# A change to a kernel

A Trainium2 kernel in Tile for eight cores. Each change is traced through the code before it is run; then its result is given, and at the end why.

## The inputs

From the reference program:

~~~python
kernel_name = 'mk_cond_resid_d1_seqx_r2_6301cc'
_drawn_inputs = setup_float32
def setup_float32(seed: int=0):
    np.random.seed(seed)
    _w = jnp.asarray
    def _rec_inputs():
        import jax
        import jax.numpy as jnp
        _rk = jax.random.key(0)
        x = -0.0002928 + 1 * jax.random.normal(jax.random.fold_in(_rk, 1), (8, 512, 512), jnp.float32)
        _lenS = 512 - jax.random.randint(jax.random.fold_in(_rk, 7), (8,), 0, max(1, 512 // 4) + 1, jnp.int32)
        _lenS2 = 512 - jax.random.randint(jax.random.fold_in(_rk, 8), (8,), 0, max(1, 512 // 4) + 1, jnp.int32)
        cond_1024 = 0.0061147 + 1.02565 * jax.random.normal(jax.random.fold_in(_rk, 11), (8, 512), jnp.float32)
        return (x, cond_1024)
    x, cond_1024 = _rec_inputs()
    def _L0_cond_setup():
        import jax, jax.numpy as jnp
        import numpy as np
        D_MODEL = 512
        NUM_HEADS = 16
        HEAD_DIM = D_MODEL // NUM_HEADS
        def _split_heads(t):
            B, S, _ = t.shape
            return t.reshape(B, S, NUM_HEADS, HEAD_DIM).transpose(0, 2, 1, 3)
        key = jax.random.key(0)
        ks = jax.random.split(key, 8)
        B, S = (4, 512)
        scale = 1.0 / np.sqrt(D_MODEL)
        return {'x': jax.random.normal(ks[0], (B, S, D_MODEL), jnp.float32), 'tokens': jax.random.normal(ks[1], (B, 1, D_MODEL), jnp.float32), 'Wq': jax.random.normal(ks[2], (D_MODEL, D_MODEL), jnp.float32) * scale, 'bq': jnp.zeros((D_MODEL,), jnp.float32), 'Wk': jax.random.normal(ks[3], (D_MODEL, D_MODEL), jnp.float32) * scale, 'bk': jnp.zeros((D_MODEL,), jnp.float32), 'Wv': jax.random.normal(ks[4], (D_MODEL, D_MODEL), jnp.float32) * scale, 'bv': jnp.zeros((D_MODEL,), jnp.float32)}
    _L0_cond_all = _L0_cond_setup()
    _L0_cond_in = {k: v for k, v in _L0_cond_all.items() if k in ('Wq', 'bq', 'Wk', 'bk', 'Wv', 'bv')}
    del _L0_cond_all
    return {'x': x, 'cond_1024': cond_1024, 'L0_cond_Wq': _L0_cond_in['Wq'], 'L0_cond_bq': _L0_cond_in['bq'], 'L0_cond_Wk': _L0_cond_in['Wk'], 'L0_cond_bk': _L0_cond_in['bk'], 'L0_cond_Wv': _L0_cond_in['Wv'], 'L0_cond_bv': _L0_cond_in['bv']}
def setup_float32(seed=0):
    import zlib
    import numpy as np
    out = dict(_drawn_inputs(seed))
    spreads = {'L0_cond_bq': (0.0, 0.38), 'L0_cond_bk': (0.0, 0.8), 'L0_cond_bv': (0.0, 0.1)}
    factors = {}
    for name, (base, spread) in spreads.items():
        noise = np.random.default_rng([zlib.crc32(name.encode()), seed]).standard_normal(out[name].shape)
        drawn = base * np.exp(spread * noise) if base else spread * noise
        out[name] = jnp.asarray(drawn.astype(out[name].dtype))
    for name, factor in factors.items():
        out[name] = (out[name] * factor).astype(out[name].dtype)
    return out
def setup_inputs():
    return {k: jnp.asarray(v).astype(jnp.bfloat16) for k, v in setup_float32(0).items()}
~~~

## The kernel

This version passes the check below.

~~~python
import math
import concourse.bass as bass
from concourse import mybir
from concourse.libnrt import (
    PhysicalAddress,
    get_dma_mask_from_physical,
    logical_to_physical_core_id,
)
from concourse.masks import make_identity
BF = mybir.dt.bfloat16
F32 = mybir.dt.float32
ACT = mybir.ActivationFunctionType
ALU = mybir.AluOpType
ENG = mybir.EngineType
R = 8
S = 512
D = 512
H = 16
HD = 32
P = 128
NT = S // P
NG = 4
ARMS = 128
C2 = 2 * P
def input_shard_spec():
    return {}
def _peer(arm, rank):
    lg = arm.logical - arm.logical % 8 + rank
    phys = logical_to_physical_core_id(lg, node_id_4=arm.node_id_4, trn_type="TRN2")
    return PhysicalAddress.from_phys(phys, node_id=arm.node_id_4)
def _mask(arm, src, dst):
    return get_dma_mask_from_physical(_peer(arm, src).phys, _peer(arm, dst).phys)
def kernel(tc, ins, outs):
    nc = tc.nc
    x, cond = ins["x"], ins["cond_1024"]
    wq, wk, wv = ins["L0_cond_Wq"], ins["L0_cond_Wk"], ins["L0_cond_Wv"]
    bq, bv = ins["L0_cond_bq"], ins["L0_cond_bv"]
    ov = outs[0][:, :, :].rearrange("r (t p) d -> p t r d", p=P)
    scale = 1.0 / math.sqrt(HD)
    with (
        tc.sbuf_pool(name="const", bufs=1) as const,
        tc.sbuf_pool(name="work", bufs=3) as work,
        tc.sbuf_pool(name="probs", bufs=20) as probs,
        tc.psum_pool(name="ps_s", bufs=3) as ps_s,
        tc.psum_pool(name="ps_m", bufs=2) as ps_m,
    ):
        recv_a = [const.tile([P, R, 2, C2], BF, name=f"recv_a{k}") for k in range(2)]
        recv_b = [const.tile([P, R, C2], BF, name=f"recv_b{k}") for k in range(NT)]
        xT = [const.tile([P, NT, S // 2], BF, name=f"xT{k}") for k in range(2)]
        w0T = [const.tile([P, NT, P], BF, name=f"w0T{k}") for k in range(2)]
        wqT = const.tile([P, NT, D - P], BF, name="wqT")
        wkT = const.tile([P, NT, D - P], BF, name="wkT")
        wvT = const.tile([P, NT, D], BF, name="wvT")
        w0 = const.tile([P, 2, D], BF, name="w0")
        xs = const.tile([P, NT, D], BF, name="xs")
        bvb = const.tile([P, D], BF, name="bvb")
        xb = const.tile([P, NT, D], F32, name="xb")
        tT = const.tile([P, NT], BF, name="tT")
        bqT = const.tile([P, NT], BF, name="bqT")
        vsb = [const.tile([P, NT, H // 2, HD + 1], BF, name=f"vsb{c}") for c in range(2)]
        ident = const.tile([P, P], BF, name="ident")
        junk = const.tile([P, S], BF, name="junk")
        dummy = const.tile([P, 1], F32, name="dummy")
        def piece_a(q):
            return recv_a[q // 2][:, 0, q % 2]
        h = S // 2
        nc.vector.memset(dummy[:], 0.0)
        with tc.manual_schedule(engines={ENG.SP, ENG.Pool, ENG.Activation}):
            nc.sync.dma_start(w0[:, 1], wk[0:P, :])
            nc.scalar.dma_start(w0[:, 0], wq[0:P, :])
            make_identity(nc, ident[:])
            for arm in tc.SwitchCoreId([ENG.SP, ENG.Pool], n=ARMS):
                me = arm.logical % R
                nc.sync.dma_start_transpose(xT[0][:], x[me, 0:h])
                nc.sync.dma_start_transpose(xT[1][:], x[me, h:])
                nc.gpsimd.dma_start(
                    tT[:], cond[me].rearrange("(t p) -> p t", p=P), allow_slow_non_contiguous=True
                )
            nc.scalar.activation(dummy[:], dummy[:], ACT.Exp)
            nc.scalar.dma_start(bqT[:], bq[:].rearrange("(t p) -> p t", p=P), allow_slow_non_contiguous=True)
            nc.sync.dma_start_transpose(wkT[:], wk[P:D, :])
            nc.sync.dma_start_transpose(wqT[:], wq[P:D, :])
            nc.sync.dma_start_transpose(wvT[:], wv[:, :])
            for arm in tc.SwitchCoreId([ENG.SP], n=ARMS):
                nc.sync.dma_start(xs[:], x[arm.logical % R].rearrange("(t p) d -> p t d", p=P))
            nc.sync.dma_start(bvb[:], bv[:].partition_broadcast(P))
        nc.vector.memset(junk[:], 0.0)
        for c in range(2):
            nc.gpsimd.memset(vsb[c][:, :, :, HD : HD + 1], 1.0)
        for t in range(NT):
            nc.gpsimd.tensor_tensor(xb[:, t], xs[:, t], bvb[:], op=ALU.add)
        qT = [[const.tile([P, h], BF, name=f"qT{g}_{k}") for k in range(2)] for g in range(NG)]
        kT = [[const.tile([P, h], BF, name=f"kT{g}_{k}") for k in range(2)] for g in range(NG)]
        pts = {}
        def w_cols(n, g):
            if g == 0:
                return w0T[n]
            return (wqT, wkT)[n][:, :, (g - 1) * P : g * P]
        def proj(n, g, k, lo=0, hi=h):
            w = w_cols(n, g)
            ps = ps_m.tile([P, hi - lo], F32, name="ps", tag="m")
            for kt in range(NT):
                nc.tensor.matmul(ps[:], w[:, kt], xT[k][:, kt, lo:hi], start=kt == 0, stop=kt == NT - 1)
            if n:
                if g == 0 and k == 0:
                    nc.scalar.copy(kT[g][k][:], ps[:])
                else:
                    nc.vector.tensor_copy(kT[g][k][:], ps[:])
            else:
                nc.vector.tensor_scalar(qT[g][k][:, lo:hi], ps[:], qb[:, g : g + 1], None, op0=ALU.add)
        def proj_k(g):
            for k in range(2):
                proj(1, g, k)
        def proj_q(g):
            for k in range(2):
                proj(0, g, k)
        def bias_q(g0, g1):
            if g0 == 0:
                pb = ps_s.tile([P, 2, NT, P], F32, name="s")[:, 0, 0]
            else:
                pb = ps_m.tile([P, NG], F32, name="pb", tag="m")
            for g in range(g0, g1):
                w = w_cols(0, g)
                for kt in range(NT):
                    nc.tensor.matmul(pb[:, g : g + 1], w[:, kt], tT[:, kt : kt + 1], start=kt == 0, stop=kt == NT - 1)
            nc.vector.scalar_tensor_tensor(
                qb[:, g0:g1], bqT[:, g0:g1], 2.0, pb[:, g0:g1], op0=ALU.mult, op1=ALU.add
            )
        def proj_v(t, c):
            cs = slice(c * C2, (c + 1) * C2)
            ts = slice((t % 2) * P, (t % 2 + 1) * P)
            pv = ps_m.tile([P, C2], F32, name="pv", tag="m")
            for kt in range(NT):
                nc.tensor.matmul(pv[:], xT[t // 2][:, kt, ts], wvT[:, kt, cs], start=kt == 0, stop=kt == NT - 1)
            nc.vector.tensor_copy(vsb[c][:, t, :, 0:HD], pv[:].rearrange("p (h d) -> p h d", d=HD))
        def score_mms(i, s, kts):
            g, q = divmod(i, NT)
            for kt in kts:
                for hh in range(4):
                    r = slice(hh * HD, (hh + 1) * HD)
                    nc.tensor.matmul(
                        s[hh // 2][:, hh % 2, kt],
                        kT[g][kt // 2][r, (kt % 2) * P : (kt % 2 + 1) * P],
                        qT[g][q // 2][r, (q % 2) * P : (q % 2 + 1) * P],
                        start=True,
                        stop=True,
                        skip_group_check=True,
                    )
        def score_tiles(i):
            pts[i] = [probs.tile([P, 2, NT, P], BF, name="pt") for _ in range(2)]
            return [ps_s.tile([P, 2, NT, P], F32, name="s") for _ in range(2)]
        def scores(i):
            s = score_tiles(i)
            score_mms(i, s, range(NT))
            for j in range(2):
                nc.scalar.activation(pts[i][j][:], s[j][:], ACT.Exp, scale=scale)
        def weigh(i):
            g, q = divmod(i, NT)
            acc = ps_m.tile([P, 4, HD + 1], F32, name="acc", tag="m")
            for hh in range(4):
                for kt in range(NT):
                    nc.tensor.matmul(
                        acc[:, hh],
                        pts[i][hh // 2][:, hh % 2, kt],
                        vsb[g // 2][:, kt, 4 * (g % 2) + hh],
                        start=kt == 0,
                        stop=kt == NT - 1,
                        skip_group_check=True,
                    )
            rec = work.tile([P, 4, 1], F32, name="rec")
            nc.vector.reciprocal(rec[:], acc[:, :, HD : HD + 1])
            tmp = work.tile([P, 4, HD], F32, name="tmp")
            nc.vector.tensor_tensor(tmp[:], acc[:, :, 0:HD], rec[:].broadcast_to([P, 4, HD]), op=ALU.mult)
            dst = piece_a(q) if g < 2 else recv_b[q][:, 0]
            nc.vector.tensor_tensor(
                dst[:, (g % 2) * P : (g % 2 + 1) * P],
                tmp[:].rearrange("p h d -> p (h d)"),
                xb[:, q, g * P : (g + 1) * P],
                op=ALU.add,
            )
        qb = const.tile([P, NG], F32, name="qb")
        with tc.collective(replica_groups=[list(range(R))], shared_outs=[t[:] for t in recv_a + recv_b], sems=7) as cc:
            done = cc.sems[6]
            def exchange(slot, mine, slots, whole, stores):
                for arm in tc.SwitchCoreId([ENG.Pool, ENG.SP], n=ARMS):
                    me = arm.logical % R
                    if me:
                        to = _peer(arm, 0)
                        cc.remote_dma(
                            slots(me),
                            mine,
                            remote_sem=cc.sems[slot],
                            pid=to.pnc,
                            routing_id=to.rid,
                            dma_engine_mask=_mask(arm, me, 0),
                            local_sem=done,
                        )
                        cc.wait_inc(
                            done,
                            bin(_mask(arm, me, 0)).count("1"),
                            acquire_for_writing=[mine],
                            block_collective=slot == 5,
                        )
                    else:
                        if slot == 0:
                            cc.wait_entry_barrier(synchronizes=[t[:] for t in recv_a + recv_b])
                        n = sum(bin(_mask(arm, r, 0)).count("1") for r in range(1, R))
                        cc.wait_inc(cc.sems[slot], n, acquire=[whole])
                        for dst, src in stores:
                            nc.sync.dma_start(dst, src)
            def send_a(k):
                exchange(
                    k,
                    recv_a[k][:, 0].rearrange("p t c -> p (t c)"),
                    lambda r: recv_a[k][:, r].rearrange("p t c -> p (t c)"),
                    recv_a[k][:],
                    [(ov[:, 2 * k + t, :, 0:C2], recv_a[k][:, :, t]) for t in range(2)],
                )
            def send_b(q):
                exchange(2 + q, recv_b[q][:, 0], lambda r: recv_b[q][:, r], recv_b[q][:], [(ov[:, q, :, C2:D], recv_b[q][:])])
            with tc.manual_schedule(engines={ENG.PE, ENG.Activation}):
                warm = ps_m.tile([P, S], F32, name="warm", tag="m")
                def spin(n):
                    for _ in range(n):
                        nc.tensor.matmul(warm[:], junk[:, 0:P], junk[:], start=True, stop=True)
                spin(5)
                for n in (1, 0):
                    tp = ps_s.tile([P, 2, NT, P], BF, name="s")
                    for kt in range(NT):
                        nc.tensor.transpose(tp[:, 0, kt], w0[:, n, kt * P : (kt + 1) * P], ident[:])
                    nc.vector.tensor_copy(w0T[n][:], tp[:, 0])
                spin(1)
                proj(1, 0, 0)
                bias_q(0, 1)
                proj(0, 0, 0, 0, P)
                s0 = score_tiles(0)
                score_mms(0, s0, range(2))
                for j in range(2):
                    nc.scalar.activation(pts[0][j][:, :, 0:2], s0[j][:, :, 0:2], ACT.Exp, scale=scale)
                proj(1, 0, 1)
                proj(0, 0, 0, P, h)
                score_mms(0, s0, range(2, NT))
                for j in range(2):
                    nc.scalar.activation(pts[0][j][:, :, 2:], s0[j][:, :, 2:], ACT.Exp, scale=scale)
                proj(0, 0, 1)
                plan = {
                    0: [(proj_k, 1)],
                    1: [(bias_q, 1, NG), (proj_q, 1)],
                    2: [(proj_v, 0, 0), (proj_v, 1, 0)],
                    3: [(proj_v, 2, 0), (proj_v, 3, 0)],
                    4: [(weigh, 0), (weigh, 1), (weigh, 2)],
                    5: [(proj_k, 2), (weigh, 3)],
                    6: [(proj_q, 2)],
                    7: [(weigh, 4), (weigh, 5), (send_a, 0), (weigh, 6)],
                    8: [(weigh, 7), (send_a, 1), (proj_v, 0, 1)],
                    9: [(proj_k, 3), (proj_v, 1, 1)],
                    10: [(proj_q, 3)],
                    11: [(proj_v, 2, 1), (proj_v, 3, 1), (weigh, 8)],
                    12: [(weigh, 9), (weigh, 10)],
                    13: [(weigh, 12), (send_b, 0), (weigh, 11)],
                    14: [(weigh, 13), (send_b, 1)],
                    15: [(weigh, 14), (send_b, 2), (weigh, 15), (send_b, 3)],
                }
                for w in range(NG * NT):
                    if w + 1 < NG * NT:
                        scores(w + 1)
                    for f, *a in plan[w]:
                        f(*a)
~~~

## The check

Each version is built for the chip and then run in the instruction-level simulator with its race detector on. The run must end, and the outputs must be finite and agree with the reference within bounds. A version can fail by a data race, a semaphore race, a deadlock, NaN or inf, wrong values, a read of memory that it has not written, or a refusal by the build. The simulator fills memory that was never written with NaN and refuses most reads of bytes that still belong to an earlier tile. Tile gives a tile its slot at its first write; tiles of one tag take their slots in the order in which the code first writes them, while other ready work may be reordered; a deadlock over slots is found when the kernel is built.

## Change 1, to the kernel above

~~~diff
--- before.py
+++ after.py
@@ -3,6 +3,7 @@
 from concourse import mybir
 from concourse.libnrt import (
     PhysicalAddress,
+    dma_engine_bitmask_d2d,
     get_dma_mask_from_physical,
     logical_to_physical_core_id,
 )
@@ -21,6 +22,7 @@
 NT = S // P
 NG = 4
 ARMS = 128
+HP = P // 2
 C2 = 2 * P
 def input_shard_spec():
     return {}
@@ -29,7 +31,9 @@
     phys = logical_to_physical_core_id(lg, node_id_4=arm.node_id_4, trn_type="TRN2")
     return PhysicalAddress.from_phys(phys, node_id=arm.node_id_4)
 def _mask(arm, src, dst):
-    return get_dma_mask_from_physical(_peer(arm, src).phys, _peer(arm, dst).phys)
+    mask = get_dma_mask_from_physical(_peer(arm, src).phys, _peer(arm, dst).phys)
+    d2d = dma_engine_bitmask_d2d()
+    return mask if mask & ~d2d == 0 else mask & ~d2d
 def kernel(tc, ins, outs):
     nc = tc.nc
     x, cond = ins["x"], ins["cond_1024"]
@@ -45,7 +49,7 @@
         tc.psum_pool(name="ps_m", bufs=2) as ps_m,
     ):
         recv_a = [const.tile([P, R, 2, C2], BF, name=f"recv_a{k}") for k in range(2)]
-        recv_b = [const.tile([P, R, C2], BF, name=f"recv_b{k}") for k in range(NT)]
+        recv_b = [const.tile([P if k < NT - 1 else HP, R, C2], BF, name=f"recv_b{k}") for k in range(NT + 1)]
         xT = [const.tile([P, NT, S // 2], BF, name=f"xT{k}") for k in range(2)]
         w0T = [const.tile([P, NT, P], BF, name=f"w0T{k}") for k in range(2)]
         wqT = const.tile([P, NT, D - P], BF, name="wqT")
@@ -55,6 +59,8 @@
         xs = const.tile([P, NT, D], BF, name="xs")
         bvb = const.tile([P, D], BF, name="bvb")
         xb = const.tile([P, NT, D], F32, name="xb")
+        xs2 = const.tile([HP, C2], BF, name="xs2")
+        xb2 = const.tile([HP, C2], F32, name="xb2")
         tT = const.tile([P, NT], BF, name="tT")
         bqT = const.tile([P, NT], BF, name="bqT")
         vsb = [const.tile([P, NT, H // 2, HD + 1], BF, name=f"vsb{c}") for c in range(2)]
@@ -82,13 +88,16 @@
             nc.sync.dma_start_transpose(wqT[:], wq[P:D, :])
             nc.sync.dma_start_transpose(wvT[:], wv[:, :])
             for arm in tc.SwitchCoreId([ENG.SP], n=ARMS):
-                nc.sync.dma_start(xs[:], x[arm.logical % R].rearrange("(t p) d -> p t d", p=P))
+                me = arm.logical % R
+                nc.sync.dma_start(xs[:], x[me].rearrange("(t p) d -> p t d", p=P))
+                nc.sync.dma_start(xs2[:], x[me, S - HP :, C2:])
             nc.sync.dma_start(bvb[:], bv[:].partition_broadcast(P))
         nc.vector.memset(junk[:], 0.0)
         for c in range(2):
             nc.gpsimd.memset(vsb[c][:, :, :, HD : HD + 1], 1.0)
         for t in range(NT):
             nc.gpsimd.tensor_tensor(xb[:, t], xs[:, t], bvb[:], op=ALU.add)
+        nc.gpsimd.tensor_tensor(xb2[:], xs2[:], bvb[0:HP, C2:], op=ALU.add)
         qT = [[const.tile([P, h], BF, name=f"qT{g}_{k}") for k in range(2)] for g in range(NG)]
         kT = [[const.tile([P, h], BF, name=f"kT{g}_{k}") for k in range(2)] for g in range(NG)]
         pts = {}
@@ -152,35 +161,39 @@
         def scores(i):
             s = score_tiles(i)
             score_mms(i, s, range(NT))
-            for j in range(2):
-                nc.scalar.activation(pts[i][j][:], s[j][:], ACT.Exp, scale=scale)
-        def weigh(i):
+            if i < NG * NT - 1:
+                for j in range(2):
+                    nc.scalar.activation(pts[i][j][:], s[j][:], ACT.Exp, scale=scale)
+            else:
+                for k in range(2):
+                    qs = slice(k * HP, (k + 1) * HP)
+                    for j in range(2):
+                        nc.scalar.activation(pts[i][j][:, :, :, qs], s[j][:, :, :, qs], ACT.Exp, scale=scale)
+        def weigh(i, k=None):
             g, q = divmod(i, NT)
-            acc = ps_m.tile([P, 4, HD + 1], F32, name="acc", tag="m")
+            n = P if k is None else HP
+            cs = slice((g % 2) * P, (g % 2 + 1) * P)
+            acc = ps_m.tile([n, 4, HD + 1], F32, name="acc", tag="m")
             for hh in range(4):
                 for kt in range(NT):
                     nc.tensor.matmul(
                         acc[:, hh],
-                        pts[i][hh // 2][:, hh % 2, kt],
+                        pts[i][hh // 2][:, hh % 2, kt, (k or 0) * HP : (k or 0) * HP + n],
                         vsb[g // 2][:, kt, 4 * (g % 2) + hh],
                         start=kt == 0,
                         stop=kt == NT - 1,
                         skip_group_check=True,
                     )
-            rec = work.tile([P, 4, 1], F32, name="rec")
-            nc.vector.reciprocal(rec[:], acc[:, :, HD : HD + 1])
-            tmp = work.tile([P, 4, HD], F32, name="tmp")
-            nc.vector.tensor_tensor(tmp[:], acc[:, :, 0:HD], rec[:].broadcast_to([P, 4, HD]), op=ALU.mult)
-            dst = piece_a(q) if g < 2 else recv_b[q][:, 0]
+            tmp = work.tile([n, 4, HD], F32, name="tmp")
             nc.vector.tensor_tensor(
-                dst[:, (g % 2) * P : (g % 2 + 1) * P],
-                tmp[:].rearrange("p h d -> p (h d)"),
-                xb[:, q, g * P : (g + 1) * P],
-                op=ALU.add,
+                tmp[:], acc[:, :, 0:HD], acc[:, :, HD : HD + 1].broadcast_to([n, 4, HD]), op=ALU.divide
             )
+            dst = piece_a(q) if g < 2 else recv_b[q + (k or 0)][:, 0]
+            res = xb2[:, cs] if k else xb[0:n, q, g * P : (g + 1) * P]
+            nc.vector.tensor_tensor(dst[:, cs], tmp[:].rearrange("p h d -> p (h d)"), res, op=ALU.add)
         qb = const.tile([P, NG], F32, name="qb")
-        with tc.collective(replica_groups=[list(range(R))], shared_outs=[t[:] for t in recv_a + recv_b], sems=7) as cc:
-            done = cc.sems[6]
+        with tc.collective(replica_groups=[list(range(R))], shared_outs=[t[:] for t in recv_a + recv_b], sems=8) as cc:
+            done = cc.sems[7]
             def exchange(slot, mine, slots, whole, stores):
                 for arm in tc.SwitchCoreId([ENG.Pool, ENG.SP], n=ARMS):
                     me = arm.logical % R
@@ -199,7 +212,7 @@
                             done,
                             bin(_mask(arm, me, 0)).count("1"),
                             acquire_for_writing=[mine],
-                            block_collective=slot == 5,
+                            block_collective=slot == 6,
                         )
                     else:
                         if slot == 0:
@@ -217,7 +230,8 @@
                     [(ov[:, 2 * k + t, :, 0:C2], recv_a[k][:, :, t]) for t in range(2)],
                 )
             def send_b(q):
-                exchange(2 + q, recv_b[q][:, 0], lambda r: recv_b[q][:, r], recv_b[q][:], [(ov[:, q, :, C2:D], recv_b[q][:])])
+                rows = ov[:, q] if q < NT - 1 else ov[(q - NT + 1) * HP : (q - NT + 2) * HP, NT - 1]
+                exchange(2 + q, recv_b[q][:, 0], lambda r: recv_b[q][:, r], recv_b[q][:], [(rows[:, :, C2:D], recv_b[q][:])])
             with tc.manual_schedule(engines={ENG.PE, ENG.Activation}):
                 warm = ps_m.tile([P, S], F32, name="warm", tag="m")
                 def spin(n):
@@ -233,11 +247,11 @@
                 proj(1, 0, 0)
                 bias_q(0, 1)
                 proj(0, 0, 0, 0, P)
+                proj(1, 0, 1)
                 s0 = score_tiles(0)
                 score_mms(0, s0, range(2))
                 for j in range(2):
                     nc.scalar.activation(pts[0][j][:, :, 0:2], s0[j][:, :, 0:2], ACT.Exp, scale=scale)
-                proj(1, 0, 1)
                 proj(0, 0, 0, P, h)
                 score_mms(0, s0, range(2, NT))
                 for j in range(2):
@@ -257,9 +271,9 @@
                     10: [(proj_q, 3)],
                     11: [(proj_v, 2, 1), (proj_v, 3, 1), (weigh, 8)],
                     12: [(weigh, 9), (weigh, 10)],
-                    13: [(weigh, 12), (send_b, 0), (weigh, 11)],
-                    14: [(weigh, 13), (send_b, 1)],
-                    15: [(weigh, 14), (send_b, 2), (weigh, 15), (send_b, 3)],
+                    13: [(weigh, 12), (send_b, 0), (weigh, 11, 0)],
+                    14: [(weigh, 13), (send_b, 1), (weigh, 11, 1)],
+                    15: [(weigh, 14), (send_b, 2), (weigh, 15, 0), (send_b, 3), (weigh, 15, 1), (send_b, 4)],
                 }
                 for w in range(NG * NT):
                     if w + 1 < NG * NT:
~~~

### Trace

1. The hunks in order.
- Import of `dma_engine_bitmask_d2d`, and `HP = 64`.
- `_mask` drops the d2d engines when others remain.
- `recv_b` grows to 5 tiles, numbers 3 and 4 having 64 partitions.
- New `xs2` bf16 [64,256] and `xb2` fp32 [64,256].
- A new SP load of `xs2`, and a Pool add that writes `xb2`.
- `scores(15)` exponentiates in four instructions of 64 queries per head.
- `weigh` gains `k`, drops `rec`, and divides directly out of `acc`.
- `sems=8`, `done` at index 7, `block_collective` at slot 6.
- `send_b` picks `rows`.
- `proj(1, 0, 1)` moves ahead of `score_tiles(0)`.
- `plan` splits `weigh` 11 and 15 and adds `send_b` 4.

2. Can `_mask` become empty? In Python `&` binds tighter than `==`, so the test is `(mask & ~d2d) == 0`. If nothing remains, the old mask is returned; otherwise the non-empty remainder is. The sender passes `_mask(arm, me, 0)` and waits on its bit count. Rank 0 sums the same function over r = 1..7. Sender and receiver counts agree for every slot. How the library routes the reduced mask is not in the printed lines.

3. Semaphores. `send_a` uses slots 0 and 1; `send_b(q)` uses `2 + q`, so 2 to 6 for q = 0..4. `done = cc.sems[7]` is distinct, and 8 semaphores are asked for. The last exchange is `send_b(4)`, slot 6, which matches `block_collective=slot == 6`. The entry barrier stays at slot 0, whose `synchronizes` list covers all five `recv_b` tiles. Each slot semaphore has one wait on rank 0 and one send per peer, so no increment can stand in for another's.

4. Row mapping of the split tiles. For q = 3, `rows = ov[0:64, 3]`, and for q = 4, `ov[64:128, 3]`; each is [64,8,512], cut to [64,8,256], the shape of `recv_b[q]`. For `weigh(11, 0)`, g = 2, q = 3, `dst = recv_b[3][:, 0]`, `cs` = 0:128. For `weigh(11, 1)`, `dst = recv_b[4][:, 0]` with pts columns 64:128. `weigh(15, k)` has g = 3 and `cs` = 128:256. Both column halves of tile 3 are written before `send_b(3)`, and of tile 4 before `send_b(4)`. Full.

5. Who writes `xb2` before `weigh(11, 1)`? `xs2` is loaded from `x[me, 448:, 256:]`, shape [64,256]; the Pool add uses `bvb[0:64, 256:]`. Partition p of `xb2` is thus row 448 + p, the row wanted by query 64 + p of tile 3. With `k` = 0, `res = xb[0:64, 3, ...]`, rows 384 to 447. Both are right, and Tile tracks the reads.

6. Does the moved `proj(1, 0, 1)` starve a slot? Tag `m` has two one-bank slots; each `ps` is freed by its copy. Tag `s` tiles come in order tp, tp, `pb`, then two from `score_tiles(0)`; the tp slots are freed by `w0T` copies that need nothing later. PE order is consistent with these. `ps_s` takes 3 × 4096 B = 6 banks and `ps_m` 2, eight in all. Nothing waits in a circle.

7. Does `pts` run out? `weigh(11, 1)` runs at trip 14, after `scores(15)`. Twenty buffers hold ten score steps; `scores(15)` needs `pts[5]` released, which `weigh(5)` did at trip 7. The split exps for 15 write queries 0:64 of both j, then 64:128, covering each `pt` before the reading half. Closed.

8. Matmuls with `n` = 64: stationary [128,64], output `acc[:, hh]` [64,33] from partition 0. Groups run one after another in the bank, head by head; a later head's start clears bits only, and earlier heads are complete by then. Each head's data stay.

9. The normalisation. The old pair was `nc.vector.reciprocal(rec[:], acc[...])`, with `rec` an SBUF tile, followed by a multiply of `acc` with `rec`: one PSUM input each. The new line is `nc.vector.tensor_tensor(tmp[:], acc[:, :, 0:HD], acc[:, :, HD : HD + 1].broadcast_to([n, 4, HD]), op=ALU.divide)`. `acc` comes from `ps_m`, a PSUM pool, so both tensor inputs are in PSUM. Is that legal? The Trainium skill's PSUM page says a VectorE instruction may take at most one tensor input from PSUM, and that a second is read as zeros without an error from the chip. The exceptions there are pointer scalars and two match pairs. The broadcast operand is [n,4,32] with a value per head, hence a tensor stream and not a [P,1] scalar. No exception applies.

10. Consequence. The divisor is `acc`'s denominator column. Under the rule it would be zero, and the quotient inf or NaN. This occurs in every `weigh` from `weigh(0)` on, on all cores. Since the operands' memories are static, a builder that enforces the operand rule would stop at the first trace of `weigh(0)`, before any run. Whether the builder tests this is not printed; the rule itself is a hardware operand rule.

11. Space. `recv_b` adds 4096 B per partition, `xs2` 512 and `xb2` 1024. With 40,960 B for `probs` and 36,864 for the receive tiles, the total is far below 208 KiB.

12. Weighing. Semaphores, row mapping, slots and the new residual tile hold. The divide with two PSUM inputs breaks an operand rule on every schedule. The forecast is a refusal at the build; next in likelihood, if the build lets it through, the simulator either takes the operands as written and agrees, or yields inf.

Verdict before the run: the build refuses it (chance of passing: 27 in 100).

### Result

The version was refused by the build.

~~~text
AssertionError: tensor_tensor: in0 and in1 cannot both be in PSUM; an instruction reads at most one non-scalar input from PSUM (copy one to SBUF first)
~~~

## Trying a fix

Steps 9 and 10 found this fault: the message's in0 is `acc[:, :, 0:HD]` and its in1 is the broadcast of `acc[:, :, HD : HD + 1]`, both in the PSUM tile `acc`. The repair brings the denominators into SBUF first; a reciprocal into `rec` of `n` partitions does so.

~~~diff
--- before.py
+++ after.py
@@ -185,8 +185,8 @@
                         skip_group_check=True,
                     )
+            rec = work.tile([n, 4, 1], F32, name="rec")
+            nc.vector.reciprocal(rec[:], acc[:, :, HD : HD + 1])
             tmp = work.tile([n, 4, HD], F32, name="tmp")
-            nc.vector.tensor_tensor(
-                tmp[:], acc[:, :, 0:HD], acc[:, :, HD : HD + 1].broadcast_to([n, 4, HD]), op=ALU.divide
-            )
+            nc.vector.tensor_tensor(tmp[:], acc[:, :, 0:HD], rec[:].broadcast_to([n, 4, HD]), op=ALU.mult)
             dst = piece_a(q) if g < 2 else recv_b[q + (k or 0)][:, 0]
             res = xb2[:, cs] if k else xb[0:n, q, g * P : (g + 1) * P]
~~~

The multiply now takes one PSUM input, `acc`, and one SBUF input, `rec`, as in the version that passed, with `n` partitions in every shape. The tag `rec` costs at most a few hundred bytes per partition. What remains open is what the build refusal hid: the reduced `_mask` with its counts, the eight semaphores, and the 64-partition sends and stores. The counts agree on both sides, so a pass is more likely than not. Chance of passing: 77 in 100.

The patched version passed the check.

The run confirms that the two-PSUM divide was the only thing the check held against this version; the patched version was not run on a chip. The patch cures the fault: the denominators reach the multiply through SBUF. It gives up the single divide and keeps every other hunk. No other printed `tensor_tensor` takes two PSUM inputs. The mask, the semaphores and the 64-row sends passed together, and no run tested one of them alone.

## Why change 1 failed

A VectorE instruction takes at most one tensor input from PSUM. The build enforces this, and the Trainium skill's page on PSUM states it for the chip. Before the change, the SBUF tile `rec` kept `weigh` within the rule: the reciprocal read PSUM alone, and the multiply read one operand from PSUM and one from SBUF. Operand memories are static, so no schedule matters.

On a chip. The build refuses this version, so no program exists and nothing reaches a chip.

The trace in hindsight. The forecast of a refusal at the build was right. Step 9 decided it by placing both inputs in `acc` and ruling out the scalar exemption. Step 10 left open whether the builder tests the rule; the message settles that it does. Step 2 left the routing of the reduced mask open; the patched version keeps `_mask` unchanged, so the check accepts it.

To carry over. When a change gives a VectorE instruction new inputs, for example by folding away an intermediate SBUF tile, check which memory each tensor input lies in: at most one may come from PSUM, and a broadcast column of the same tile counts as a second, while a [P, 1] pointer scalar does not count.
